# A change to a kernel

A Trainium2 kernel in raw Bass. Each change is traced through the code before it is run; then its result is given, and at the end why.

## The inputs

From the reference program:

~~~python
kernel_name = 'mk_perceiver_d2_seqx_r2_d7f2dc'
~~~

The reference program's inputs, by name, type and shape:

~~~text
x: float32 [1, 512, 512]
ctx_1024: float32 [1, 8192, 512]
mask_S2_ik0: int32 [8192]
L0_xattn_qkv_w: float32 [1536, 512]
L0_xattn_proj_w: float32 [512, 512]
L0_xattn_proj_b: float32 [512]
L0_attn_sin: float32 [2048, 32]
L0_attn_cos: float32 [2048, 32]
L0_attn_decay: float32 [16, 2, 1]
L0_attn_Wq: float32 [512, 512]
L0_attn_Wv: float32 [512, 512]
L0_attn_Wo: float32 [512, 512]
L0_attn_Wg: float32 [512, 512]
L0_attn_ln_g: float32 [512]
L0_attn_ln_b: float32 [512]
L0_ffn_w_gate: float32 [1536, 512]
L0_ffn_w_up: float32 [1536, 512]
L0_ffn_w_down: float32 [512, 1536]
L1_xattn_Wq: float32 [512, 512]
L1_xattn_Wkv: float32 [64, 512]
L1_xattn_Wc: float32 [512, 512]
L1_attn_W_in: float32 [2320, 512]
L1_attn_conv_w: float32 [1280, 4]
L1_attn_conv_b: float32 [1280]
L1_attn_dt_bias: float32 [16]
L1_attn_A_log: float32 [16]
L1_attn_D: float32 [16]
L1_attn_norm_w: float32 [1024]
L1_attn_W_out: float32 [512, 1024]
L1_ffn_w1: float32 [2048, 512]
L1_ffn_conv_w: float32 [2048, 1, 3]
L1_ffn_conv_b: float32 [2048]
L1_ffn_w2: float32 [512, 2048]
~~~

## The kernel

This version passes the check below. Parts that the changes do not touch are left out, as marked.

~~~python
from contextlib import ExitStack
import concourse.bass as bass
from concourse import mybir
F32 = mybir.dt.float32
F16 = mybir.dt.float16
BF16 = mybir.dt.bfloat16
I32 = mybir.dt.int32
U32 = mybir.dt.uint32
ALU = mybir.AluOpType
ACT = mybir.ActivationFunctionType
AX = mybir.AxisListType
RMAX = bass.bass_isa.ReduceOp.max
RADD = bass.bass_isa.ReduceOp.add
P = 128
D = 512
DT = D // P
N = 512
NT = N // P
M = 8192
MT = M // P
CH = 4
NCH = MT // CH
PAIRS = NCH // 2
EPS = 1e-5
ROUND = 12582912.0
FF0 = 1536
F0T = FF0 // P
QB = 32
GU_PIECES = 16
GU_PIECE = 2 * FF0 * D // P // GU_PIECES
ATT_H = 16
DH = D // ATT_H
SSM_H = 16
SSM_P = 64
SSM_I = SSM_H * SSM_P
SSM_N = 128
CONV = SSM_I + 2 * SSM_N
CVT = CONV // P
IT = SSM_I // P
PROJ = 2 * SSM_I + 2 * SSM_N + SSM_H
FF1 = 2048
F1T = FF1 // P
QP = PROJ // 4
W_UP = 64.0
NEG = -1e30
Q_SCALE = float(D // 8) ** -0.5
def layout(v, np):
    def arr(name):
        return np.asarray(v[name])
    def blocks32(w):
        o, i = w.shape
        return w.reshape(o // QB, QB, i // P, P // QB, QB).transpose(3, 1, 2, 0, 4).reshape(P, (i // P) * o)
    def columns(x):
        return x.reshape(-1, P).T
# ... lines 55 to 58 left out
    out = {
# ... lines 60 to 73 left out
        "Wk1T": np.tile(wkv[:DH].T, (1, P // DH)), "Wv1T": np.tile(wkv[DH:].T, (1, P // DH)),
# ... lines 75 to 85 left out
def perceiver_kernel(nc, a, out):
    ctx = ExitStack()
    with ctx:
        def sb(name, shape, dt):
            return ctx.enter_context(nc.sbuf_tensor(name, shape, dt))
        def sem(name):
            return ctx.enter_context(nc.semaphore(name))
        X = sb("X", [P, NT, D], F32)
        XN = sb("XN", [P, NT, D], F32)
        XT = sb("XT", [P, DT, N], F32)
        IDENT = sb("IDENT", [P, P], F32)
        ONES = sb("ONES", [P, P], F32)
        MEANW = sb("MEANW", [P, P], F32)
        UPPER = sb("UPPER", [P, P], F32)
        IDENTB = sb("IDENTB", [P, P], BF16)
        FUTUREB = sb("FUTUREB", [P, P], BF16)
        ZROW = sb("ZROW", [1, D], F16)
        MASKI = sb("MASKI", [P, MT], I32)
        MASK = sb("MASK", [P, MT], F32)
        W_RECIP = sb("W_RECIP", [P, 8], F32)
        W_MEAN = sb("W_MEAN", [P, 2], F32)
        EPSC = sb("EPSC", [P, 1], F32)
        STATS = sb("STATS", [P, NT, 6], F32)
        MV = sb("MV", [P, NT, 2], F32)
        STD = sb("STD", [P, NT], F32)
        RSTD = sb("RSTD", [P, NT], F32)
        COLS = sb("COLS", [P, 64], F32)
        SM = sb("SM", [P, 64], F32)
        arena = sb("arena", [P, 178 * 256], F32)
        PS = ctx.enter_context(nc.psum_tensor("PS", [P, 8, 512], F32))
        def view(at, shape, dt=F32):
            size = 2 if dt in (F16, BF16) else 4
            n = 1
            for s in shape:
                n *= s
            v = arena[:, at // 4:(at + n * size) // 4]
            if dt != F32:
                v = v.bitcast(dt)
            if len(shape) == 1:
                return v
            if len(shape) == 2:
                return v.rearrange("p (a b) -> p a b", a=shape[0])
            return v.rearrange("p (a b c) -> p a b c", a=shape[0], b=shape[1])
        K = 1024
        def marks(*names):
            return {name: n + 1 for n, name in enumerate(names)}
        PE_MARK = marks("s0_turned", "s0_spread", "s0_close", "s0_den", "s1_mean", "s1_var", "s4_dt_psum", "s4_sums", "s5_scale_psum")
        DVE_MARK = marks("s0_mask", "s0_colmax", "s0_o", "s1_rstd", "w_scale", "s3_memidx", "s4_dtb", "s4_dta", "s4_sums_read", "s4_la", "s5_taps", "s5_scale",
                          "s5_out_scale")
        ACT_MARK = marks("s1_std", "s3_mks_hi", "s4_softplus", "s4_ela", "s4_rms")
        POOL_MARK = marks("s0_primed", "const_ready", "s1_wall", "s3_primed", "s3_iota", "s3_ones", "s4_pad", "s4_wout")
# ... lines 137 to 158 left out
        def settle(eng):
            eng.sem_inc(settled, 1)
        def norm_tile(dve, stage, t):
            n = NT * stage + t + 1
            dve.bn_stats(STATS[:, t, :], X[:, t, :]).then_inc(ln_stats, 1)
            dve.wait_ge(ln_stats, n)
            dve.bn_aggr(MV[:, t, :], STATS[:, t, :]).then_inc(ln_var, 1)
            dve.wait_ge(ln_std, n)
            dve.reciprocal(RSTD[:, t:t + 1], STD[:, t:t + 1]).then_inc(ln_rstd, 1)
            dve.wait_ge(ln_rstd, n)
            return dve.tensor_scalar(XN[:, t, :], X[:, t, :], MV[:, t, 0:1], RSTD[:, t:t + 1],
                                     ALU.subtract, ALU.mult)
        def norm_act(act, stage):
            for t in range(NT):
                act.wait_ge(ln_var, NT * stage + t + 1)
                act.activation(STD[:, t:t + 1], MV[:, t, 1:2], ACT.Sqrt, bias=EPSC[:, 0:1]).then_inc(ln_std, 1)
        def add_tile(dve, stage, t, scale=None):
            dve.wait_ge(out_psum, NT * stage + t + 1)
            if scale is None:
                ins = dve.tensor_tensor(X[:, t, :], PS[:, 4 + t, :], X[:, t, :], ALU.add)
            else:
                ins = dve.scalar_tensor_tensor(out=X[:, t, :], in0=PS[:, 4 + t, :], scalar=scale, in1=X[:, t, :],
                                               op0=ALU.mult, op1=ALU.add)
            ins.then_inc(x_done, 1)
            dve.wait_ge(x_done, NT * stage + t + 1)
        def turn_tile(pe, stage, t):
            pe.wait_ge(ln_xn, NT * stage + t + 1)
            for c in range(DT):
                ins = pe.transpose(PS[:, c, t * P:(t + 1) * P], XN[:, t, c * P:(c + 1) * P], IDENT[:, :])
                if t == NT - 1:
                    ins.then_inc(xt_psum, 1)
        def keep_warm(pe, bank, rounds):
            with pe.Fori(0, rounds):
                for _ in range(8):
                    pe.matmul(PS[:, bank, 0:P], IDENT[:, :], ONES[:, :], start=True, stop=True)
        def matmul_split(pe, out, weights, moving, c, n):
            (w_hi, w_lo), (m_hi, m_lo) = weights, moving
            pe.matmul(out, w_hi, m_hi, start=(c == 0), stop=False)
            pe.matmul(out, w_hi, m_lo, start=False, stop=False)
            return pe.matmul(out, w_lo, m_hi, start=False, stop=(c == n - 1))
        def transpose_x_act(act, stage):
            for c in range(DT):
                act.wait_ge(xt_psum, DT * stage + c + 1)
                act.copy(XT[:, c, :], PS[:, c, :]).then_inc(xt_ready, 1)
        class Order:
            def __init__(self, eng, s):
                self.eng, self.s, self.n = eng, s, 0
            def __call__(self, ins):
                self.n += 1
                ins.then_inc(self.s, 1)
                self.eng.wait_ge(self.s, self.n)
            def note(self, ins):
                self.n += 1
                ins.then_inc(self.s, 1)
            def wait(self):
                self.eng.wait_ge(self.s, self.n)
        XT_HI = XT[:, 0:2, :].rearrange("p a b -> p (a b)").bitcast(F16).rearrange("p (c n) -> p c n", c=DT)
        XT_LO = XT[:, 2:4, :].rearrange("p a b -> p (a b)").bitcast(F16).rearrange("p (c n) -> p c n", c=DT)
        def split_x_act(act, stage):
            for c in range(DT):
                act.wait_ge(xt_psum, DT * stage + c + 1)
                act.copy(XT_HI[:, c, :], PS[:, c, :]).then_inc(xt_hi, 1)
        def split_x_dve(dve, before):
            for c in range(DT):
                dve.wait_ge(xt_hi, DT * before + c + 1)
                dve.tensor_tensor(XT_LO[:, c, :], PS[:, c, :], XT_HI[:, c, :], ALU.subtract).then_inc(xt_ready, 1)
        ST = view(0, [MT, N])
        CR = view(128 * K, [2, CH, 512])
        CHI = view(144 * K, [2, CH, 512], F16)
        CLO = view(152 * K, [2, CH, 512], F16)
        QHI = view(160 * K, [DT, N], F16)
        QLO = view(164 * K, [DT, N], F16)
        PHI = view(160 * K, [CH, N], F16)
        PLO = view(172 * K, [CH, N], F16)
        PSUMS = view(164 * K, [N])
        RUNMAX = view(168 * K, [N])
        COLMAX = COLS[:, 4:4 + NT]
        SPREAD = PS[:, 6, :]
        RAW = [XN.rearrange("p a b -> p (a b)")[:, b * GU_PIECE:(b + 1) * GU_PIECE] for b in range(2)]
        GU_BLK = GU_PIECE // QB
        GU_COLS = XN.rearrange("p a b -> p (a b)")[:, 2 * GU_PIECE:2 * GU_PIECE + 5 * GU_BLK].rearrange(
            "p (a b) -> p a b", b=GU_BLK)
        GU_MAX, GU_SC, GU_RC = GU_COLS[:, 0, :], GU_COLS[:, 1:3, :], GU_COLS[:, 3:5, :]
        TURNED = XT.rearrange("p a b -> p (a b)")[:, 0:GU_PIECE]
        OUT_HI = view(170 * K, [2, GU_PIECE], F16)
        OUT_LO = view(173 * K, [2, GU_PIECE], F16)
        WQ = view(0, [DT, D])
        WK = view(8 * K, [DT, D])
        WQK = view(16 * K, [DT, D])
        PROJT = XN
        WVT = XT
        O = view(0, [NT, D])
        Z = view(8 * K, [DT, D])
        BIAS = view(176 * K, [D])
# ... lines 253 to 257 left out
        s2_w = sem("s2_w")
        s2_w_hi = sem("s2_w_hi")
        s2_w_lo = sem("s2_w_lo")
# ... lines 261 to 285 left out
        gu_hi = nc.dram_tensor("gu_hi", [GU_PIECES, P, GU_PIECE], F16).ap()
        gu_lo = nc.dram_tensor("gu_lo", [GU_PIECES, P, GU_PIECE], F16).ap()
        SPILLED = 2 * 16
        ctx_rows = a["ctx"].rearrange("(k j p) c -> k p j c", j=CH, p=P)
        BANKS = 8
        AHEAD_SPLIT = 2
        AHEAD_TILES = CH + 1
        AHEAD_BANK = BANKS
# ... lines 294 to 304 left out
            def chunk_in(c, b):
                sp.wait_ge(s0_hi, c + 1)
                sp.wait_ge(s0_lo, c + 1)
                sp.dma_start(CR[:, b], a["ctxT"][c]).then_inc(s0_chunk[b], 16)
            def gu_in(p, b):
                sp.dma_start(RAW[b], a["ffnGU"][p]).then_inc(s2_raw[b], 16)
            def spill(p, b):
                sp.wait_ge(s2_w_lo, p + 1)
                sp.dma_start(gu_hi[p], OUT_HI[:, b, :]).then_inc(s2_spill[b], 16)
                sp.dma_start(gu_lo[p], OUT_LO[:, b, :]).then_inc(s2_spill[b], 16)
            def row_in(c, b):
                sp.wait_ge(s0_c_hi, c + 1)
                sp.wait_ge(s0_c_lo, c + 1)
                sp.dma_start(CR[:, b], ctx_rows[c]).then_inc(s0_row[b], 16)
# ... lines 319 to 375 left out
            def low(c, b):
                pool.wait_ge(s0_hi, c + 1 + AHEAD_SPLIT)
                settle(pool)
                pool.tensor_tensor(CLO[:, b], CR[:, b], CHI[:, b], ALU.subtract).then_inc(s0_lo, 1)
            def scale_raw(p, b):
                w = RAW[b].rearrange("p (k s) -> p k s", s=QB)
                pool.wait_ge(s2_brc, p + 1)
                pool.tensor_tensor(w, w, GU_RC[:, b, :].unsqueeze(2).to_broadcast([P, GU_BLK, QB]),
                                   ALU.mult).then_inc(s2_scaled, 1)
# ... lines 385 to 400 left out
        def s0_act(act, link):
# ... lines 402 to 409 left out
            def round_raw(p, b):
                act.wait_ge(s2_scaled, p + 1)
                act.activation(RAW[b], RAW[b], ACT.Copy, bias=ROUND).then_inc(s2_rounded, 1)
            def turned_hi(p, half, b):
                act.wait_ge(s2_w, p + 1)
                act.wait_ge(s2_spill[b], (half + 1) * SPILLED)
                settle(act)
                act.activation(OUT_HI[:, b, :], TURNED, ACT.Copy, scale=W_UP).then_inc(s2_w_hi, 1)
            def chunk_hi(c, b, landed):
                act.wait_ge(s0_chunk[b], landed)
                act.wait_ge(s0_scores, (c - 1) * CH + AHEAD_TILES)
                settle(act)
                act.activation(CHI[:, b], CR[:, b], ACT.Copy).then_inc(s0_hi, 1)
            def s0_take(c, half, b):
                for j in range(CH):
                    k = c * CH + j
                    act.wait_ge(s0_scores, k + 1 + AHEAD_TILES)
                    act.activation(ST[:, k, :], PS[:, b * CH + j, :], ACT.Copy).then_inc(s0_copied, 1)
                    if j == 2:
                        turned_hi(c, half, b)
            def s0_row_hi(c, b, landed):
                act.wait_ge(s0_row[b], landed)
                act.wait_ge(s0_pv, (c - 1) * CH + AHEAD_TILES)
                act.activation(CHI[:, b], CR[:, b], ACT.Copy).then_inc(s0_c_hi, 1)
            def s0_weights(c):
                for j in range(CH):
                    k = c * CH + j
                    act.wait_ge(s0_shift, k + 1)
                    act.activation(ST[:, k, :], ST[:, k, :], ACT.Exp).then_inc(s0_exp, 1)
                    act.wait_ge(s0_exp, k + 1)
                    act.wait_ge(s0_pv, k + 2)
                    settle(act)
                    act.activation(PHI[:, j, :], ST[:, k, :], ACT.Copy, scale=MASK[:, bass.ds(k, 1)]).then_inc(s0_p_hi, 1)
            round_raw(0, 0)
            with act.Fori(0, PAIRS - 1) as i:
# ... lines 445 to 450 left out
            act.wait_ge(s0_row[0], 16)
            act.activation(CHI[:, 0], CR[:, 0], ACT.Copy).then_inc(s0_c_hi, 1)
            s0_take(NCH - 1, PAIRS - 1, 1)
            act.wait_ge(dve_marks, DVE_MARK["s0_mask"])
# ... lines 455 to 465 left out
        def s0_dve(dve, link):
# ... lines 467 to 469 left out
            for t in range(NT):
                link(dve.tensor_tensor(X[:, t, :], X[:, t, :], BIAS, ALU.add))
            dve.tensor_scalar(MASK[:, :], MASKI[:, :], 0.0, None, ALU.not_equal).then_inc(dve_marks, 1)
            for c in range(DT):
                dve.wait_ge(s0_q_hi, c + 1)
                dve.scalar_tensor_tensor(out=QLO[:, c, :], in0=PS[:, c, :], scalar=Q_SCALE, in1=QHI[:, c, :],
                                         op0=ALU.mult, op1=ALU.subtract).then_inc(s0_q_lo, 1)
            dve.memset(RUNMAX, -3.0e38).then_inc(s0_max, 1)
            def s0_take_max(c, b, j):
                k = c * CH + j
                dve.wait_ge(s0_copied, k + 1 + AHEAD_BANK)
                dve.wait_ge(s0_max, k + 1 + AHEAD_BANK)
                settle(dve)
                dve.tensor_tensor(RUNMAX, PS[:, b * CH + j, :], RUNMAX, ALU.max).then_inc(s0_max, 1)
            def raw_scales(p, half, b, steps):
                dve.wait_ge(s2_raw[b], half * 16 + 16)
                w = RAW[b].rearrange("p (k s) -> p k s", s=QB)
                dve.tensor_reduce(GU_MAX, w, AX.X, ALU.max, apply_absolute_value=True).then_inc(s2_stepped, 1)
                dve.wait_ge(s2_stepped, steps + 1)
                dve.tensor_scalar(GU_SC[:, b, :], GU_MAX, 1.0 / 7.0, 1e-12, ALU.mult, ALU.max).then_inc(s2_stepped, 1)
                dve.wait_ge(s2_stepped, steps + 2)
                dve.reciprocal(GU_RC[:, b, :], GU_SC[:, b, :]).then_inc(s2_brc, 1)
            def raw_turned(p, b, steps):
                w = RAW[b].rearrange("p (k s) -> p k s", s=QB)
                dve.wait_ge(s2_rounded, p + 1)
                dve.scalar_tensor_tensor(out=w, in0=w, scalar=ROUND,
                                         in1=GU_SC[:, b, :].unsqueeze(2).to_broadcast([P, GU_BLK, QB]),
                                         op0=ALU.subtract, op1=ALU.mult).then_inc(s2_stepped, 1)
                dve.wait_ge(s2_stepped, steps + 1)
                dve.transpose(TURNED, RAW[b]).then_inc(s2_w, 1)
            def turned_lo(p, b):
                dve.wait_ge(s2_w_hi, p + 1)
                dve.scalar_tensor_tensor(out=OUT_LO[:, b, :], in0=TURNED, scalar=W_UP, in1=OUT_HI[:, b, :],
                                         op0=ALU.mult, op1=ALU.subtract).then_inc(s2_w_lo, 1)
            def s0_chunk_max(c, half, b, last=False):
                s0_take_max(c, b, 0)
                if not last:
                    raw_scales(c + 1, half + b, 1 - b, 3 * c + 2)
                s0_take_max(c, b, 1)
                raw_turned(c, b, 3 * c + (2 if last else 4))
                s0_take_max(c, b, 2)
                s0_take_max(c, b, 3)
                turned_lo(c, b)
# ... lines 513 to 525 left out
            def s0_shift_tile(k):
                dve.tensor_tensor(ST[:, k, :], ST[:, k, :], SPREAD, ALU.subtract).then_inc(s0_shift, 1)
            def s0_chunk_low(c, ahead):
                for j in range(CH):
                    k = c * CH + j
                    if ahead:
                        s0_shift_tile(k + CH)
                    dve.wait_ge(s0_p_hi, k + 1)
                    dve.wait_ge(s0_pv, k + 2)
                    settle(dve)
                    dve.scalar_tensor_tensor(out=PLO[:, j, :], in0=ST[:, k, :], scalar=MASK[:, bass.ds(k, 1)],
                                             in1=PHI[:, j, :], op0=ALU.mult, op1=ALU.subtract).then_inc(s0_p_lo, 1)
                    dve.wait_ge(s0_sum, k + 1)
                    dve.tensor_tensor(PSUMS, PSUMS, ST[:, k, :], ALU.add).then_inc(s0_sum, 1)
# ... lines 540 to 641 left out
        RW = view(18 * K, [4, DT, D])
        STATE = view(50 * K, [DT, N])
        SQ = STATE
        Y = view(58 * K, [DT, N])
        GATE = view(66 * K, [DT, N])
        RSTDB = view(74 * K, [N])
        WABS = view(0, [2, 2048])
        LAM, LNG, LNB = SM[:, 0:DT], SM[:, DT:2 * DT], SM[:, 2 * DT:3 * DT]
# ... lines 650 to 657 left out
        def s1_loads(sp):
            for n, name in enumerate(("WvT", "WqT", "WgT", "WoT")):
                sp.dma_start(RW[:, n], a[name].rearrange("(t p) c -> p t c", p=P)).then_inc(w_in[1], 16)
            for dst, name in ((LAM, "lam"), (LNG, "lng"), (LNB, "lnb")):
                sp.dma_start(dst, a[name]).then_inc(w_in[1], 16)
        def s1_pool(pool, link):
            scale_pieces(pool)
            pool.wait_ge(s1_abs, 8)
            pool.partition_all_reduce(COLS[:, 56:64], COLS[:, 48:56], P, RADD).then_inc(pool_marks, 1)
        def s1_act(act, link):
            act.wait_ge(x_done, NT * 1)
# ... lines 669 to 671 left out
            for e in range(DT):
                for r in (2 * e, 2 * e + 1):
                    act.wait_ge(raw_in[r % 2], 16 * (r // 2 + 1))
                    act.activation(WABS[:, r % 2, :], WABS[:, r % 2, :], ACT.Abs,
                                   accum_out=COLS[:, 48 + r:49 + r]).then_inc(s1_abs, 1)
                add_round(act, e)
                if e < DT - 1:
# ... lines 679 to 686 left out
            act.wait_ge(pe_marks, PE_MARK["s1_var"])
            act.activation(RSTDB, PS[:, 5, :], ACT.Sqrt, bias=EPSC[:, 0:1]).then_inc(act_marks, 1)
            norm_act(act, 2)
        def s1_dve(dve, link):
# ... lines 691 to 703 left out
            for e in range(DT):
                dve.tensor_tensor(Y[:, e, :], Y[:, e, :], PS[:, 4, :], ALU.subtract).then_inc(s1_cent, 1)
            dve.wait_ge(act_marks, ACT_MARK["s1_std"])
            dve.reciprocal(RSTDB, RSTDB).then_inc(dve_marks, 1)
# ... lines 708 to 753 left out
        UP = view(0, [F0T, N])
        GT = view(24 * K, [F0T, N])
        SG = view(48 * K, [F0T, N])
        PIECE = FF0
        PIECES = F0T * D // PIECE
        WEIGHTS = GU_PIECES + PIECES
        FRAW = view(76 * K, [PIECES, PIECE])
        NBLK = PIECE // QB
        BSC = view(100 * K, [PIECES, NBLK])
        BRC = view(102 * K + 512, [PIECES, NBLK])
        FWP = view(154 * K, [PIECES, PIECE])
        GU_HI_IN = view(106 * K, [GU_PIECES, GU_PIECE], F16)
        GU_LO_IN = view(130 * K, [GU_PIECES, GU_PIECE], F16)
        GU_HI = view(106 * K, [2, DT, FF0], F16)
        GU_LO = view(130 * K, [2, DT, FF0], F16)
        DNW = view(154 * K, [F0T, D])
        TILE_MAG = SM[:, 40:64].rearrange("p (a b) -> p a b", a=2)
        SLICES = 6
        PER = F0T // SLICES
        AM = COLS[:, 8:13]
        AR = COLS[:, 16:21]
        SC = COLS[:, 24:29]
        SCP = COLS[:, 29:30]
        RC = COLS[:, 32:37]
        s2_scale = sem("s2_scale")
        s2_mag = sem("s2_mag")
        s2_tmag = sem("s2_tmag")
        s2_all = sem("s2_all")
        s2_up_psum = sem("s2_up_psum")
        s2_up = sem("s2_up")
        s2_gt_psum = sem("s2_gt_psum")
        s2_gt = sem("s2_gt")
        s2_gt_r = sem("s2_gt_r")
# ... lines 787 to 789 left out
        s2_sg_r = sem("s2_sg_r")
        s2_hid = sem("s2_hid")
        def s2_loads(sp):
            for p in range(PIECES):
                sp.dma_start(FRAW[:, p, :], a["ffnD"][p]).then_inc(s2_raw[p], 16)
            for s in s2_spill:
                sp.wait_ge(s, (PAIRS + 1) * SPILLED)
            sp.wait_ge(pe_marks, PE_MARK["s0_den"])
            for half in range(2):
                rows = slice(half * GU_PIECES // 2, (half + 1) * GU_PIECES // 2)
                for dst, src in ((GU_HI_IN, gu_hi), (GU_LO_IN, gu_lo)):
                    sp.dma_start(dst[:, rows, :], src[rows].rearrange("n p f -> p n f")).then_inc(w_in[0], 16)
        def requantise(dve, link, p):
            if p < PIECES:
# ... lines 804 to 808 left out
            if p >= 2:
                p -= 2
                w = FRAW[:, p, :].rearrange("p (k s) -> p k s", s=QB)
                dve.wait_ge(s2_rounded, GU_PIECES + p + 1)
                link(dve.scalar_tensor_tensor(out=w, in0=w, scalar=ROUND,
                                              in1=BSC[:, p, :].unsqueeze(2).to_broadcast([P, NBLK, QB]),
                                              op0=ALU.subtract, op1=ALU.mult))
                dve.transpose(FWP[:, p, :], FRAW[:, p, :]).then_inc(s2_w, 1)
        def scale_pieces(pool):
            for p in range(PIECES):
                w = FRAW[:, p, :].rearrange("p (k s) -> p k s", s=QB)
                pool.wait_ge(s2_brc, GU_PIECES + p + 1)
                pool.tensor_tensor(w, w, BRC[:, p, :].unsqueeze(2).to_broadcast([P, NBLK, QB]),
                                   ALU.mult).then_inc(s2_scaled, 1)
        def add_round(act, p):
            act.wait_ge(s2_scaled, GU_PIECES + p + 1)
            act.activation(FRAW[:, p, :], FRAW[:, p, :], ACT.Copy, bias=ROUND).then_inc(s2_rounded, 1)
        def tiles(v, k):
            return v[:, k * PER:(k + 1) * PER, :]
        def s2_pool(pool, link):
            for n in range(5):
                pool.wait_ge(s2_mag, n + 1)
                pool.partition_all_reduce(AR[:, n:n + 1], AM[:, n:n + 1], P, RMAX).then_inc(s2_all, 1)
        def s2_act(act, link):
            split_x_act(act, 2)
            for g in range(F0T):
                act.wait_ge(s2_gt_psum, g + 1)
                act.activation(GT[:, g, :], PS[:, g % 8, :], ACT.Copy, scale=1.0 / W_UP).then_inc(s2_gt, 1)
            def take_up(g):
                act.wait_ge(s2_up_psum, g + 1)
                act.activation(UP[:, g, :], PS[:, (F0T + g) % 8, :], ACT.Copy, scale=1.0 / W_UP).then_inc(s2_up, 1)
            def gate_round(k):
                act.activation(tiles(GT, k), tiles(GT, k), ACT.Copy, scale=RC[:, 1:2], bias=ROUND).then_inc(s2_gt_r, 1)
            def gate_sigmoid(k):
                act.wait_ge(s2_gt_q, k + 1)
                act.activation(tiles(SG, k), tiles(GT, k), ACT.Sigmoid, scale=SC[:, 1:2]).then_inc(s2_sig, 1)
            def sigmoid_round(k):
                act.wait_ge(s2_sig, k + 1)
                act.activation(tiles(SG, k), tiles(SG, k), ACT.Copy, scale=65536.0, bias=ROUND).then_inc(s2_sg_r, 1)
            act.wait_ge(s2_scale, 2)
            gate_round(0)
# ... lines 850 to 861 left out
            for k in range(2):
                act.activation(tiles(GT, k), tiles(GT, k), ACT.Copy, scale=RC[:, 2:3], bias=ROUND).then_inc(s2_gt_r, 1)
            act.wait_ge(s2_scale, 4)
            for k in range(SLICES):
                act.activation(tiles(UP, k), tiles(UP, k), ACT.Copy, scale=RC[:, 3:4], bias=ROUND).then_inc(s2_up_r, 1)
                if k + 2 < SLICES:
                    act.activation(tiles(GT, k + 2), tiles(GT, k + 2), ACT.Copy, scale=RC[:, 2:3],
                                   bias=ROUND).then_inc(s2_gt_r, 1)
            act.wait_ge(s2_scale, 5)
            for k in range(SLICES):
                act.activation(tiles(GT, k), tiles(GT, k), ACT.Copy, scale=RC[:, 4:5], bias=ROUND).then_inc(s2_gt_r, 1)
            norm_act(act, 3)
        def s2_dve(dve, link):
            def scale_of(n, unit=None):
                dve.wait_ge(s2_all, n + 1)
                if unit is not None:
                    link(dve.tensor_scalar(AR[:, n:n + 1], AR[:, n:n + 1], unit, None, ALU.mult))
                link(dve.tensor_scalar(SC[:, n:n + 1], AR[:, n:n + 1], 1.0 / 32767.0, 1e-12, ALU.mult, ALU.max))
                if unit is None:
                    dve.reciprocal(RC[:, n:n + 1], SC[:, n:n + 1]).then_inc(s2_scale, 1)
                else:
                    link(dve.reciprocal(RC[:, n:n + 1], SC[:, n:n + 1]))
                    dve.tensor_scalar(RC[:, n:n + 1], RC[:, n:n + 1], unit, None, ALU.mult).then_inc(s2_scale, 1)
            dve.wait_ge(s2_tmag, NT)
            dve.tensor_reduce(AM[:, 0:1], TILE_MAG[:, 0, 0:NT], AX.X, ALU.max).then_inc(s2_mag, 1)
# ... lines 887 to 889 left out
            for t in range(NT):
                dve.tensor_scalar(XN[:, t, :], XN[:, t, :], ROUND, SC[:, 0:1], ALU.subtract, ALU.mult).then_inc(ln_xn, 1)
            split_x_dve(dve, 0)
            def tile_magnitude(n, v, g, copied):
                dve.wait_ge(copied, g + 1)
                dve.tensor_reduce(TILE_MAG[:, n, g:g + 1], v[:, g, :], AX.X, ALU.max,
                                  apply_absolute_value=True).then_inc(s2_tmag, 1)
            for g in range(F0T):
                tile_magnitude(0, GT, g, s2_gt)
            dve.wait_ge(s2_tmag, NT + F0T)
            dve.tensor_reduce(AM[:, 1:2], TILE_MAG[:, 0, :], AX.X, ALU.max).then_inc(s2_mag, 1)
            scale_of(1)
            def gate_whole(k):
                dve.wait_ge(s2_gt_r, k + 1)
                dve.tensor_scalar(tiles(GT, k), tiles(GT, k), ROUND, None, ALU.subtract).then_inc(s2_gt_q, 1)
            def gated(k):
                dve.wait_ge(s2_sg_r, k + 1)
                link(dve.tensor_scalar(tiles(SG, k), tiles(SG, k), ROUND, 65535.0, ALU.subtract, ALU.min))
                link(dve.scalar_tensor_tensor(out=tiles(GT, k), in0=tiles(SG, k), scalar=1.0 / 65536.0, in1=tiles(GT, k),
                                              op0=ALU.mult, op1=ALU.mult))
                dve.tensor_reduce(TILE_MAG[:, 0, k:k + 1], tiles(GT, k), AX.XY, ALU.max,
                                  apply_absolute_value=True).then_inc(s2_tmag, 1)
# ... lines 912 to 918 left out
            for k in range(1, SLICES):
                gated(k)
                while early < 2 * k - 1:
                    tile_magnitude(1, UP, early, s2_up)
                    early += 1
            dve.wait_ge(s2_tmag, NT + F0T + SLICES + early)
            dve.tensor_reduce(AM[:, 2:3], TILE_MAG[:, 0, 0:SLICES], AX.X, ALU.max).then_inc(s2_mag, 1)
            tile_magnitude(1, UP, early, s2_up)
            scale_of(2, unit=SC[:, 1:2])
            for g in range(early + 1, F0T):
                tile_magnitude(1, UP, g, s2_up)
            dve.wait_ge(s2_tmag, NT + 2 * F0T + SLICES)
            dve.tensor_reduce(AM[:, 3:4], TILE_MAG[:, 1, :], AX.X, ALU.max).then_inc(s2_mag, 1)
            scale_of(3)
            for k in range(SLICES):
                dve.wait_ge(s2_up_r, k + 1)
                link(dve.tensor_scalar(tiles(UP, k), tiles(UP, k), ROUND, None, ALU.subtract))
                dve.wait_ge(s2_gt_r, SLICES + k + 1)
                link(dve.scalar_tensor_tensor(out=tiles(GT, k), in0=tiles(GT, k), scalar=ROUND, in1=tiles(UP, k),
                                              op0=ALU.subtract, op1=ALU.mult))
                dve.tensor_reduce(TILE_MAG[:, 1, k:k + 1], tiles(GT, k), AX.XY, ALU.max,
                                  apply_absolute_value=True).then_inc(s2_tmag, 1)
            dve.wait_ge(s2_tmag, NT + 2 * F0T + 2 * SLICES)
            dve.tensor_reduce(AM[:, 4:5], TILE_MAG[:, 1, 0:SLICES], AX.X, ALU.max).then_inc(s2_mag, 1)
            dve.wait_ge(s2_scale, 4)
            link(dve.tensor_scalar(SCP, SC[:, 2:3], SC[:, 3:4], None, ALU.mult))
            scale_of(4, unit=SCP)
            for k in range(SLICES):
                dve.wait_ge(s2_gt_r, 2 * SLICES + k + 1)
                dve.tensor_scalar(tiles(GT, k), tiles(GT, k), ROUND, SC[:, 4:5], ALU.subtract,
                                  ALU.mult).then_inc(s2_hid, 1)
            for t in range(NT):
                add_tile(dve, 2, t)
                norm_tile(dve, 3, t).then_inc(ln_xn, 1)
        def s2_pe(pe):
            for t in range(NT):
                turn_tile(pe, 2, t)
            for n, psum in enumerate((s2_gt_psum, s2_up_psum)):
                if n == 0:
                    pe.wait_ge(w_in[0], 2 * 16 + 4 * 16)
                for g in range(F0T):
                    at = n * F0T + g
                    if at >= 8:
                        if at - 8 < F0T:
                            pe.wait_ge(s2_gt, at - 7)
                        else:
                            pe.wait_ge(s2_up, at - 7 - F0T)
                    for c in range(DT):
                        if at == 0:
                            pe.wait_ge(xt_ready, DT * 2 + c + 1)
                        cols = slice(g * P, (g + 1) * P)
                        ins = matmul_split(pe, PS[:, at % 8, :], (GU_HI[:, n, c, cols], GU_LO[:, n, c, cols]),
                                           (XT_HI[:, c, :], XT_LO[:, c, :]), c, DT)
                    ins.then_inc(psum, 1)
            pe.wait_ge(s2_w, WEIGHTS)
            for g in range(F0T):
                pe.wait_ge(s2_hid, g // PER + 1)
                for t in range(NT):
                    ins = pe.matmul(PS[:, 4 + t, :], GT[:, g, t * P:(t + 1) * P], DNW[:, g, :],
                                    start=(g == 0), stop=(g == F0T - 1))
                    if g == F0T - 1:
                        ins.then_inc(out_psum, 1)
            for t in range(NT):
                turn_tile(pe, 3, t)
        W12B = view(53 * K, [8, 2048], F16)
        WQ1 = view(86 * K, [DT, D])
        WK1 = view(94 * K, [DT, P])
        WV1 = view(96 * K, [DT, P])
        WC1 = view(98 * K, [DT, D])
# ... lines 988 to 992 left out
        QST = view(37 * K, [ATT_H, N], F16)
        SHIFT = view(146 * K, [DT, 2, N], F16)
        TRAW = view(154 * K, [2048])
        TMID = view(162 * K, [2048])
        TOP8 = view(170 * K, [2, NT, 8])
        IDX8 = view(171 * K, [2, NT, 8], U32)
        TOPV = view(172 * K, [NCH, NT])
        TOPI = view(172 * K + 512, [NCH, NT])
        FROM_END = view(173 * K, [NCH, NT], I32)
        FROM_ENDF = view(173 * K + 512, [NCH, NT])
        BEST = view(174 * K, [NT])
        MEMIDX = view(174 * K + 64, [NT], U32)
        NMAX = view(174 * K + 512, [DT, NT, 4])
        MEM = view(154 * K, [NT, D])
        MEMT = view(162 * K, [DT, N])
        MKS = view(170 * K, [N], F16)
        MVAL = view(171 * K, [NT, DH])
        PT = view(106 * K, [16, N])
        ATTT = view(138 * K, [DT, N])
        DEN = view(154 * K, [N])
        WINH = view(0, [4 * DT, QP], F16)
        WINL = view(18 * K + 512, [4 * DT, QP], F16)
        WINRAW = [XN[:, 2 * b:2 * b + 2, :].rearrange("p a b -> p (a b)")[:, 0:QP] for b in range(2)]
        UNITS = NT * ATT_H
        GROUPS = DT
        PAIRS_G = 2 * NT
        ENTRIES = GROUPS * (PAIRS_G + 1)
        MSHIFT = 64.0
        LAG = 4
# ... lines 1022 to 1052 left out
        def s3_sp(sp):
            sp.wait_ge(s2_w, WEIGHTS)
            sp.dma_start(WQ1, a["Wq1T"].rearrange("(t p) c -> p t c", p=P)).then_inc(w_in[3], 16)
            sp.dma_start(WK1, a["Wk1T"].rearrange("(t p) c -> p t c", p=P)).then_inc(w_in[3], 16)
            sp.dma_start(WV1, a["Wv1T"].rearrange("(t p) c -> p t c", p=P)).then_inc(w_in[3], 16)
            sp.dma_start(WC1, a["Wc1T"].rearrange("(t p) c -> p t c", p=P)).then_inc(w_in[3], 16)
            sp.wait_ge(pool_marks, POOL_MARK["s3_primed"])
            sp.wait_ge(s2_up_psum, F0T)
            with sp.Fori(0, PAIRS) as i:
                for b in range(2):
# ... lines 1063 to 1081 left out
        def shift_entry(g):
            return g * (PAIRS_G + 1) + PAIRS_G
        def s3_pool(pool, link):
# ... lines 1085 to 1090 left out
            pool.sem_inc(pool_marks, 1)
            pool.wait_ge(s2_up_psum, F0T)
            with pool.Fori(0, PAIRS) as i:
                for b in range(2):
# ... lines 1095 to 1099 left out
                    pool.wait_ge(s3_hi, c + 1 + AHEAD_SPLIT)
                    pool.tensor_tensor(CLO3[:, b], CR3[:, b], CHI3[:, b], ALU.subtract).then_inc(s3_lo, 1)
                    pool.wait_ge(s3_win_hi, c + 1)
                    pool.tensor_tensor(WINL[:, c, :], WINRAW[b], WINH[:, c, :], ALU.subtract).then_inc(s3_win_lo, 1)
            pool.wait_ge(x_done, NT * 3)
            pool.iota(FROM_END, pattern=[[-CH * P, NCH], [0, NT]], base=M, channel_multiplier=0).then_inc(pool_marks, 1)
# ... lines 1106 to 1113 left out
        def s3_act(act, link):
# ... lines 1115 to 1118 left out
            with act.Fori(0, PAIRS) as i:
                for b in range(2):
                    c = i * 2 + b
                    act.wait_ge(s3_win[b], i * 16 + 16)
                    act.activation(WINRAW[b], WINRAW[b], ACT.Copy, scale=W_UP).then_inc(s3_win_up, 1)
                    act.wait_ge(s3_win_up, c + 1)
                    act.activation(WINH[:, c, :], WINRAW[b], ACT.Copy).then_inc(s3_win_hi, 1)
            act.wait_ge(s3_q_hi, DT)
            act.wait_ge(s3_q_lo, DT)
# ... lines 1128 to 1134 left out
            act.wait_ge(s3_kv_psum, 1)
            act.activation(MKS[0:96, :], PS[0:96, 4, :], ACT.Copy, scale=float(DH) ** -0.5).then_inc(act_marks, 1)
            def shift_hi(g):
                e = shift_entry(g)
                act.wait_ge(s3_entry, e + 1)
                act.activation(SHIFT[0:4, g, 0, :], PS[0:4, 2 * (e % 2), :], ACT.Copy,
                               scale=1.0 / MSHIFT).then_inc(s3_row_hi, 1)
            shift_hi(0)
            for n in range(UNITS):
# ... lines 1144 to 1150 left out
        def s3_dve(dve, link):
            for e in range(DT):
                dve.wait_ge(s3_q_hi, e + 1)
                dve.tensor_tensor(QLO3[:, e, :], PS[:, 4 + e, :], QHI3[:, e, :], ALU.subtract).then_inc(s3_q_lo, 1)
            with dve.Fori(0, PAIRS) as i:
                for b in range(2):
# ... lines 1157 to 1170 left out
                    if b == 0:
# ... lines 1172 to 1174 left out
                        dve.wait_ge(s3_clip, i + 2)
                        dve.tensor_scalar(TMID, TMID, -1.0, ROUND, ALU.max, ALU.add).then_inc(s3_whole, 1)
                        dve.wait_ge(s3_whole, i + 1)
                        dve.tensor_scalar(W12B[:, i, :], TMID, ROUND, None, ALU.subtract).then_inc(s3_tern, 1)
            dve.wait_ge(pool_marks, POOL_MARK["s3_iota"])
            link(dve.tensor_copy(FROM_ENDF, FROM_END))
# ... lines 1181 to 1187 left out
            dve.scalar_tensor_tensor(out=MKS[64:96, :], in0=PS[64:96, 4, :], scalar=float(DH) ** -0.5,
                                     in1=MKS[64:96, :], op0=ALU.mult, op1=ALU.subtract).then_inc(s3_kv, 1)
            def take_max(e):
                g, i = e // (PAIRS_G + 1), e % (PAIRS_G + 1)
                dve.wait_ge(s3_entry, e + 1)
                bank = 2 * (e % 2)
                dve.tensor_reduce(NMAX[:, g, i // 2, 2 * (i % 2):2 * (i % 2) + 2], PS[:, bank:bank + 2, :], AX.X, ALU.max,
                                  negate=True).then_inc(s3_taken[e % 2], 1)
            def shift_lo(g):
                e = shift_entry(g)
                dve.wait_ge(s3_row_hi, g + 1)
                dve.scalar_tensor_tensor(out=SHIFT[0:4, g, 1, :], in0=PS[0:4, 2 * (e % 2), :], scalar=1.0 / MSHIFT,
                                         in1=SHIFT[0:4, g, 0, :], op0=ALU.mult, op1=ALU.subtract
                                         ).then_inc(s3_taken[e % 2], 1)
# ... lines 1202 to 1288 left out
            def shifted(n):
                g, m, j = n // 16, (n // 4) % 4, n % 4
                if n % 16 == 0:
                    pe.wait_ge(s3_qst, 12 * 16 + 32 * (g + 1))
                if n >= 2:
                    pe.wait_ge(s3_p, n - 1)
                pe.matmul(PS[:, 4 + n % 2, :], MKS[0:98, m * P:(m + 1) * P], QST[0:98, 4 * g + j, :],
                          start=True, stop=True).then_inc(s3_logits, 1)
            def values():
                for t in range(NT):
                    for c in range(DT):
                        ins = pe.matmul(PS[:, 7, t * DH:(t + 1) * DH], MEMT[:, c, t * P:(t + 1) * P], WV1[:, c, 0:DH],
                                        start=(c == 0), stop=(c == DT - 1))
                ins.then_inc(s3_kv_psum, 1)
# ... lines 1303 to 1343 left out
        WIN_HI = view(0, [DT, PROJ], F16)
        WIN_LO = view(18 * K + 512, [DT, PROJ], F16)
        WOUT = view(37 * K, [IT, D])
        XBC = view(85 * K, [CVT, N + 3])
        CV = view(106 * K, [CVT, N])
        ZG = view(127 * K, [NT, SSM_I])
        YS = view(143 * K, [NT, SSM_I])
        DTX = view(85 * K, [SSM_I + SSM_P])
        WDTX = view(90 * K, [SSM_I])
        DECAY = view(94 * K, [SSM_H, P])
        BNAT = view(163 * K, [P])
        HS = view(102 * K, [SSM_I])
        TMP = view(159 * K, [SSM_I])
        YT_HI = view(106 * K, [IT, N], F16)
        YT_LO = view(114 * K, [IT, N], F16)
        WOUT_HI = view(0, [IT, D], F16)
        WOUT_LO = view(8 * K, [IT, D], F16)
        SMALL = 164 * K
        CONVW = view(SMALL, [CVT, 4])
        CONVB = view(SMALL + 256, [CVT])
        DTB = view(SMALL + 512, [SSM_H])
        ALOG = view(SMALL + 768, [SSM_H])
        SSMD = view(SMALL + 1024, [SSM_H])
        NORMW = view(SMALL + 1280, [IT])
        DTV = view(SMALL + 1536, [NT, SSM_H])
        DTA = view(SMALL + 1792, [NT, SSM_H])
        DTVA = view(SMALL + 1536, [2 * NT, SSM_H])
        SUMS = view(SMALL + 3584, [2, NT, SSM_H])
        DTE = view(SMALL + 2048, [NT, SSM_H])
        LA = view(SMALL + 4096, [3, NT, SSM_H])
        ELA = view(SMALL + 5120, [3, NT, SSM_H])
        NLA = view(SMALL + 2304, [NT, SSM_H])
        MS = view(SMALL + 3072, [NT])
        RMS = view(SMALL + 3328, [NT])
# ... lines 1378 to 1401 left out
        def heads(v, n=SSM_H):
            return v.rearrange("p (h c) -> p h c", h=n)
        def s4_loads(sp):
            sp.dma_start(WOUT, a["WoutT"].rearrange("(t p) c -> p t c", p=P)).then_inc(w_in[4], 16)
        def s4_sp(sp):
            sp.wait_ge(x_done, NT * 4)
            for dst, name in ((CONVW, "convw"), (CONVB, "convb"), (NORMW, "normw")):
                sp.dma_start(dst, a[name]).then_inc(small_in, 16)
            for dst, name in ((DTB, "dtb"), (ALOG, "alog"), (SSMD, "ssmd")):
                sp.dma_start(dst, a[name].partition_broadcast(P)).then_inc(small_in, 16)
# ... lines 1412 to 1654 left out
        CO = view(122 * K, [F1T, N])
        HQ = view(154 * K, [F1T, N], F16)
        FCW = view(0, [F1T, 3])
        FCB = view(1 * K, [F1T])
        FCWS = view(2 * K, [F1T, 3])
        MAGS = view(3 * K, [F1T, NT])
        H_BANKS = 6
        TURN_LAG = 3
        LAST = 4
        XCL = COLS[:, 0:4]
        XSC = COLS[:, 4:8]
        XUNIT = COLS[:, 8:12]
        HCL = COLS[:, 12:16]
        HSC = COLS[:, 16:20]
        OSC = COLS[:, 20:24]
# ... lines 1670 to 1678 left out
        def s5_sp(sp):
            sp.wait_ge(x_done, NT * 5)
            sp.dma_start(FCW, a["fconvw"]).then_inc(small_in, 16)
            sp.dma_start(FCB, a["fconvb"]).then_inc(small_in, 16)
        def s5_pool(pool, link):
            for g in range(F1T):
                pool.wait_ge(s5_rounded, g + 1)
                pool.tensor_scalar(HQ[:, g, :], CO[:, g, :], 1.0, -ROUND, ALU.mult, ALU.add).then_inc(s5_hq, 1)
# ... lines 1687 to 1700 left out
        def quantise_row_tile(dve, link, t):
            link(norm_tile(dve, 5, t))
            link(dve.tensor_reduce(XCL[:, t:t + 1], XN[:, t, :], AX.X, ALU.max, apply_absolute_value=True))
            link(dve.tensor_scalar(XCL[:, t:t + 1], XCL[:, t:t + 1], 1e-5, None, ALU.max))
            link(dve.reciprocal(XSC[:, t:t + 1], XCL[:, t:t + 1]))
            link(dve.tensor_scalar(XSC[:, t:t + 1], XSC[:, t:t + 1], 127.0, None, ALU.mult))
            link(dve.tensor_scalar(XN[:, t, :], XN[:, t, :], XSC[:, t:t + 1], ROUND, ALU.mult, ALU.add))
            link(dve.tensor_scalar(XUNIT[:, t:t + 1], XCL[:, t:t + 1], 1.0 / 127.0, None, ALU.mult))
            dve.tensor_scalar(XN[:, t, :], XN[:, t, :], ROUND, XUNIT[:, t:t + 1], ALU.subtract, ALU.mult).then_inc(ln_xn, 1)
# ... lines 1710 to 1782 left out
        def _(sp):
            for part in (s0_sp, s3_sp, s4_sp, s5_sp):
                part(sp)
            for t in range(NT):
                sp.wait_ge(x_done, NT * 5 + t + 1)
                sp.dma_start(out[t * P:(t + 1) * P, :], X[:, t, :]).then_inc(out_done, 16)
            sp.wait_ge(out_done, 16 * NT)
        @block.gpsimd
        def _(pool):
            link = Order(pool, pool_order)
            setup_pool(pool, link)
            for part in (s0_pool, s1_pool, s2_pool, s3_pool, s4_pool, s5_pool):
                part(pool, link)
        @block.scalar
        def _(act):
            link = Order(act, act_order)
            act.wait_ge(pool_marks, POOL_MARK["const_ready"])
            for part in (s0_act, s1_act, s2_act, s3_act, s4_act, s5_act):
                part(act, link)
        @block.vector
        def _(dve):
            link = Order(dve, dve_order)
            dve.wait_ge(x_in, 16)
            dve.wait_ge(pool_marks, POOL_MARK["const_ready"])
            for part in (s0_dve, s1_dve, s2_dve, s3_dve, s4_dve, s5_dve):
                part(dve, link)
        @block.tensor
        def _(pe):
            pe.wait_ge(pool_marks, POOL_MARK["const_ready"])
            for part in (s0_pe, s1_pe, s2_pe, s3_pe, s4_pe, s5_pe):
                part(pe)
def kernel(**inputs):
# ... lines 1815 to 1820 left out
    for name, value in layout(inputs, np).items():
        value = np.ascontiguousarray(value)
        arrays[f"in_{name}"] = value
        aps[name] = nc.dram_tensor(f"in_{name}", value.shape, mb.dt.from_np(value.dtype), kind="ExternalInput").ap()
    out = nc.dram_tensor("out_latents", (N, D), F32, kind="ExternalOutput").ap()
# ... lines 1826 to 1829 left out
~~~

## The check

Each version is built for the chip and then run in the instruction-level simulator with its race detector on. The run must end, and the outputs must be finite and agree with the reference within bounds. A version can fail by a data race, a semaphore race, a deadlock, NaN or inf, wrong values, a read of memory that it has not written, or a refusal by the build. The simulator fills memory that was never written with NaN and refuses most reads of bytes that still belong to an earlier tile. The race detector takes semaphore waits and drains, with what follows from them, as order. Queue order serves between TensorE's matmuls and transposes, except in the row-tile case below; on another engine it does not order a compute instruction's write after an earlier compute instruction's read, whatever the distance. It also counts as data races, when nothing orders them, two engines on one PSUM bank and 32-partition quadrant, reads included; two matmuls from different row tiles of one tiling mode into one bank and quadrant; and two Pool instructions in which different Q7 cores both read or both write the same 16 partitions, the cores being counted from each operand's start partition. A wait on an engine's compute instruction covers its earlier compute instructions. Most reads of SBUF or PSUM bytes last written under another tensor's name are refused, padding included.

## Change 1, to the kernel above

~~~diff
--- before.py
+++ after.py
@@ -766,7 +766,13 @@
         GU_LO_IN = view(130 * K, [GU_PIECES, GU_PIECE], F16)
         GU_HI = view(106 * K, [2, DT, FF0], F16)
         GU_LO = view(130 * K, [2, DT, FF0], F16)
-        DNW = view(154 * K, [F0T, D])
+        GROUP = PIECE // D
+        DN_HI = view(72 * K, [PIECES, GROUP, D], F16)
+        DN_LO = [XN.rearrange("p a b -> p (a b)").bitcast(F16).rearrange("p (g n) -> p g n", n=D)[:, p * GROUP:(p + 1) * GROUP, :]
+                 for p in range(2)]
+        DN_LO += [view(154 * K + p * 3 * K, [GROUP, D], F16) for p in range(2)]
+        HID_HI = view(48 * K, [F0T, N], F16)
+        HID_LO = view(60 * K, [F0T, N], F16)
         TILE_MAG = SM[:, 40:64].rearrange("p (a b) -> p a b", a=2)
         SLICES = 6
         PER = F0T // SLICES
@@ -774,6 +780,7 @@
         AR = COLS[:, 16:21]
         SC = COLS[:, 24:29]
         SCP = COLS[:, 29:30]
+        HUNIT = COLS[:, 30:31]
         RC = COLS[:, 32:37]
         s2_scale = sem("s2_scale")
         s2_mag = sem("s2_mag")
@@ -834,6 +841,10 @@
             for g in range(F0T):
                 act.wait_ge(s2_gt_psum, g + 1)
                 act.activation(GT[:, g, :], PS[:, g % 8, :], ACT.Copy, scale=1.0 / W_UP).then_inc(s2_gt, 1)
+                if g < PIECES:
+                    act.wait_ge(s2_w, WEIGHTS)
+                    act.activation(DN_HI[:, g].rearrange("p a b -> p (a b)"), FWP[:, g, :], ACT.Copy,
+                                   scale=W_UP).then_inc(s2_w_hi, 1)
             def take_up(g):
                 act.wait_ge(s2_up_psum, g + 1)
                 act.activation(UP[:, g, :], PS[:, (F0T + g) % 8, :], ACT.Copy, scale=1.0 / W_UP).then_inc(s2_up, 1)
@@ -870,6 +881,8 @@
             act.wait_ge(s2_scale, 5)
             for k in range(SLICES):
                 act.activation(tiles(GT, k), tiles(GT, k), ACT.Copy, scale=RC[:, 4:5], bias=ROUND).then_inc(s2_gt_r, 1)
+                act.wait_ge(s2_gt_r, 2 * SLICES + k + 1)
+                act.activation(tiles(HID_HI, k), tiles(GT, k), ACT.Copy, bias=-ROUND).then_inc(s2_sg_r, 1)
             norm_act(act, 3)
         def s2_dve(dve, link):
             def scale_of(n, unit=None):
@@ -896,6 +909,13 @@
                                   apply_absolute_value=True).then_inc(s2_tmag, 1)
             for g in range(F0T):
                 tile_magnitude(0, GT, g, s2_gt)
+                if g < PIECES:
+                    dve.wait_ge(s2_w_hi, GU_PIECES + g + 1)
+                    if g >= 2:
+                        dve.wait_ge(s2_w_lo, GU_PIECES + 1)
+                    dve.scalar_tensor_tensor(out=DN_LO[g].rearrange("p a b -> p (a b)"), in0=FWP[:, g, :], scalar=W_UP,
+                                             in1=DN_HI[:, g].rearrange("p a b -> p (a b)"),
+                                             op0=ALU.mult, op1=ALU.subtract).then_inc(s2_w_lo, 1)
             dve.wait_ge(s2_tmag, NT + F0T)
             dve.tensor_reduce(AM[:, 1:2], TILE_MAG[:, 0, :], AX.X, ALU.max).then_inc(s2_mag, 1)
             scale_of(1)
@@ -943,12 +963,13 @@
             dve.wait_ge(s2_scale, 4)
             link(dve.tensor_scalar(SCP, SC[:, 2:3], SC[:, 3:4], None, ALU.mult))
             scale_of(4, unit=SCP)
+            link(dve.tensor_scalar(HUNIT, SC[:, 4:5], 1.0 / W_UP, None, ALU.mult))
             for k in range(SLICES):
-                dve.wait_ge(s2_gt_r, 2 * SLICES + k + 1)
-                dve.tensor_scalar(tiles(GT, k), tiles(GT, k), ROUND, SC[:, 4:5], ALU.subtract,
-                                  ALU.mult).then_inc(s2_hid, 1)
-            for t in range(NT):
-                add_tile(dve, 2, t)
+                dve.wait_ge(s2_sg_r, SLICES + k + 1)
+                dve.scalar_tensor_tensor(out=tiles(HID_LO, k), in0=tiles(GT, k), scalar=ROUND, in1=tiles(HID_HI, k),
+                                         op0=ALU.subtract, op1=ALU.subtract).then_inc(s2_hid, 1)
+            for t in range(NT):
+                add_tile(dve, 2, t, scale=HUNIT)
                 norm_tile(dve, 3, t).then_inc(ln_xn, 1)
         def s2_pe(pe):
             for t in range(NT):
@@ -970,12 +991,13 @@
                         ins = matmul_split(pe, PS[:, at % 8, :], (GU_HI[:, n, c, cols], GU_LO[:, n, c, cols]),
                                            (XT_HI[:, c, :], XT_LO[:, c, :]), c, DT)
                     ins.then_inc(psum, 1)
-            pe.wait_ge(s2_w, WEIGHTS)
+            pe.wait_ge(s2_w_lo, WEIGHTS)
             for g in range(F0T):
                 pe.wait_ge(s2_hid, g // PER + 1)
+                w_hi, w_lo = DN_HI[:, g // GROUP, g % GROUP, :], DN_LO[g // GROUP][:, g % GROUP, :]
                 for t in range(NT):
-                    ins = pe.matmul(PS[:, 4 + t, :], GT[:, g, t * P:(t + 1) * P], DNW[:, g, :],
-                                    start=(g == 0), stop=(g == F0T - 1))
+                    rows = slice(t * P, (t + 1) * P)
+                    ins = matmul_split(pe, PS[:, 4 + t, :], (HID_HI[:, g, rows], HID_LO[:, g, rows]), (w_hi, w_lo), g, F0T)
                     if g == F0T - 1:
                         ins.then_inc(out_psum, 1)
             for t in range(NT):
~~~

### Trace

**Step 1. Hunks in order.**
- Views: `DNW` goes; `GROUP`, `DN_HI` (72K), `DN_LO` (two pieces in `XN`, two at 154K and 157K), `HID_HI` (48K), `HID_LO` (60K) come.
- `HUNIT = COLS[:, 30:31]`.
- `s2_act`, gate loop: for g<4, wait `s2_w`, write `DN_HI`, increment `s2_w_hi`.
- `s2_act`, last loop: wait `s2_gt_r`, write `HID_HI`, increment `s2_sg_r`.
- `s2_dve`, gate loop: for g<4, wait `s2_w_hi` (and `s2_w_lo` for g>=2), write `DN_LO[g]`, increment `s2_w_lo`.
- `s2_dve`, tail: `HUNIT`, `HID_LO` with `s2_hid`, `add_tile(..., scale=HUNIT)`.
- `s2_pe`: wait `s2_w_lo`; three fp16 matmuls per (g, t) into banks 4..7.

**Step 2. Shapes.** `PIECES` = 12*512/1536 = 4, `GROUP` = 3. `DN_HI` is 4*3*512*2 = 12K, so 72K..84K. `XN` is 2048 fp32 = 4096 fp16 = 8 rows of 512; p=0 takes rows 0..2, p=1 rows 3..5, inside it. `DN_LO[2]` is 154K..157K, `DN_LO[3]` 157K..160K. `HID_HI` is 48K..60K, `HID_LO` 60K..72K. The old `DNW` row g was flat elements g*512 of `FWP`; now piece g//3, row g%3 gives the same: g=0 is (0,0), g=7 is (2,1), g=11 is (3,2). Nothing passes the 178K arena.

**Step 3. Does `DN_HI` overwrite live data?** It lies over `RSTDB` (74K..76K), part of `GATE` (66K..74K), `FRAW[0]` (76K..82K) and 2K of `FRAW[1]`. ACT writes after `act.wait_ge(s2_w, WEIGHTS)`, 20 = 16 + 4 transposes, so every `FRAW` read on DVE is complete. Stage 1 buffers end before stage 2's `XN` is made, and `s2_gt_psum` 1 follows that. The `WQ1` load begins at 86K, above 84K. The order is by semaphore.

**Step 4. `DN_LO[2]` and `[3]` inside `FWP[0]` (154K..160K).** Both readers of `FWP[0]` must be done: ACT's `DN_HI[:, 0]` and DVE's `DN_LO[0]`. At g=2 DVE waits `s2_w_hi` 19, which covers ACT pieces 0..2, then `s2_w_lo` 17, which is `DN_LO[0]` complete after 16 increments from `turned_lo`. At g=3 the waits are 20 and 17. `FWP[2]` and `FWP[3]` start at 166K and are untouched. DVE's own read of `FWP` after its transpose is ordered through ACT's wait on `s2_w`.

**Step 5. `DN_LO[0]` and `[1]` in `XN`: are the stage 2 transposes finished?** DVE writes after `tile_magnitude(0, GT, 0, s2_gt)`, whose `wait_ge(s2_gt, 1)` follows ACT's wait on `s2_gt_psum` 1. PE issued those matmuls after all `turn_tile(pe, 2, t)`, and completes in order. So the transposes no longer read `XN`.
Is it overwritten too early? `norm_tile(dve, 3, 0)` writes `XN[:, 0, :]` after `out_psum` 9, raised on g=11, t=0. Rows 0..5 are read for g=0..5, across all t, earlier in PE order; g=11 for t=1..3 reads `DN_LO[3]` at 157K. That closes it for DVE.
`WINRAW` in `XN` is loaded by hidden lines of `s3_sp`. ACT reads `WINRAW` only after `norm_act(act, 3)`; a load placed before stage 3's norm would be overwritten by that norm, so a correct loop loads it after stage 3's transposes. The hidden wait itself is not claimed.

**Step 6. `HID_HI` and `HID_LO` over `SG` (48K..72K).** The last readers of `SG` are DVE's linked `gated` instructions and ACT's in-place rounding. ACT writes `HID_HI` after `s2_scale` 5, a later DVE instruction. DVE's `HID_LO` comes after the linked reads were waited for, and ACT's `SG` work was waited for through `s2_sg_r`. `W12B` (53K..85K) overlaps `HID_*` and `DN_HI`, but DVE writes it in `s3_dve`, after `add_tile(2, 3)` waited for `out_psum` 12, all down matmuls. `QST` (37K..53K) carries the stage 3 queries, which depend on that sum; its exact writer is left out.

**Step 7. Tail counts.** `s2_gt_r`: 6 + 6 + 6. ACT at k=0 waits 13, k=3 waits 16, k=5 waits 18, each met by the increment just issued. `s2_sg_r`: 6 sigmoid rounds, then 7..12; DVE waits 7, 10, 12. `s2_hid` still reaches 6, and PE waits g//2+1, 1..6. `s2_w_lo` reaches 16+4 = 20 = `WEIGHTS`. Each semaphore has one incrementing engine, so no other increment can meet a wait. `s2_w_hi` is likewise ACT alone.

**Step 8. Could the new waits form a cycle?** ACT at g=0 waits for `s2_w` 20; the rounds it depends on are in `s1_act`. The calls of `requantise` are left out; no printed `s2_dve` line makes one. DVE at g waits for ACT's `DN_HI[g]`; ACT at g+1 waits only for PE. PE at bank reuse waits for `s2_gt`, which ACT raises independently of DVE. No cycle appears in the printed lines.

**Step 9. Values.** After rounding, `GT` = ROUND + q, |q| up to about 32767. ACT computes fp32 q, written as fp16, below 65504. `HID_LO` = q - hi, an integer of at most 8, exact. Weights are 64w split the same way; only lo*lo is dropped, near 2^-22 relative. PSUM holds 64*sum(q*w). `scale_of(4, unit=SCP)` leaves `SC[:, 4]` as the full dequantisation factor, since `unit` multiplied `AR` first and `RC` afterwards. `HUNIT` = SC4/64 restores the old product. It is linked before `add_tile` reads it.

**Step 10. Legality and PSUM.** The matmul operands are fp16 [128,128] and [128,512], one bank. `start` is true only at g=0's first product, one group per bank, `stop` on the last at g=11. `add_tile` has one PSUM input, and its other operands start at partition 0. ACT `Copy` takes an immediate bias already in this code. Banks 4..7 were emptied before `s2_hid` 1, since the `UP` magnitudes precede `scale_of(3)`. `COLS` column 30 lies between `SCP` (29) and `RC` (32). The `XN` bitcast stays the same tensor, so no name changes.

**Step 11. RAW to PE.** `HID_HI` reaches PE through `s2_sg_r` then `s2_hid`; `DN_HI` through `s2_w_hi` then `s2_w_lo`. Both are transitive waits. `TRAW` at 154K overlaps `DN_LO[2]` and `[3]`; its guard is left out.

**Step 12. Weighing.** No fault was found. The riskiest new access is `DN_LO[2]`/`[3]` over `FWP[0]`, closed by `dve.wait_ge(s2_w_lo, GU_PIECES + 1)` together with the `s2_w_hi` wait; next is `DN_LO[0]` in `XN` against `norm_tile(3, 0)`, closed by `out_psum` with g as the outer loop. The left-out stage 3 prefetch is the remaining doubt. The forecast is a pass.

Verdict before the run: it passes the check (chance of passing: 85 in 100).

### Result

The version passed the check.

## Why change 1 passed

A near version failed with a data race:

~~~text
RaceCondition: Single-core race (core 0)
WRITE(arena) without proper synchronization with prior op READ(arena) which is DVE instruction #487, but this WRITE is only synchronized with DVE instructions through #485.
Prior Instruction I-2594 : DVE TensorScalarPtr wait:S[s2_w_hi]>=17 out=[dt.float16@XN_set:[[4096, 128], [1, 1536]]] in=[dt.float32@arena_set+39424:[[45568, 128], [1, 1536]], 64, dt.float16@arena_set+36864:[[91136, 128], [1, 1536]]] op0=AluOpType.mult reverse0=False op1=AluOpType.subtract reverse1=False apply_transpose=False is_tensor_scalar_addr=False is_scalar_tensor_tensor=True is_tensor_tensor_scan=False negate_second_output=False  update:S[s2_w_lo]++1
[cut]
~~~

From that version to this one:

~~~diff
--- before.py
+++ after.py
@@ -912,4 +912,6 @@
                 if g < PIECES:
                     dve.wait_ge(s2_w_hi, GU_PIECES + g + 1)
+                    if g >= 2:
+                        dve.wait_ge(s2_w_lo, GU_PIECES + 1)
                     dve.scalar_tensor_tensor(out=DN_LO[g].rearrange("p a b -> p (a b)"), in0=FWP[:, g, :], scalar=W_UP,
                                              in1=DN_HI[:, g].rearrange("p a b -> p (a b)"),
~~~

The easiest place to break is the reuse of `FWP[:, 0]` (154K to 160K) by `DN_LO[2]` (154K to 157K) and `DN_LO[3]` (157K to 160K). The same engine reads `FWP[:, 0]` to make `DN_LO[0]`. The check's rule decides: on an engine other than TensorE, queue order does not order a compute instruction's write after an earlier compute instruction's read.

The near version's message shows this. Prior instruction I-2594 waits `s2_w_hi>=17`, writes 1536 fp16 elements of `XN`, reads fp32 arena offset 39424 (39424 * 4 = 154K) and increments `s2_w_lo`. That is the `DN_LO[0]` instruction, DVE #487. The later write was synchronised only through DVE #485. The message does not print that write; it is likely `DN_LO[2]` at g=2.

The wait on `s2_w_hi` does not help, because ACT's `DN_HI` writes follow the transposes through `s2_w`, not `DN_LO[0]`. The differing lines add, for g >= 2, `dve.wait_ge(s2_w_lo, GU_PIECES + 1)`, that is 17: 16 from `turned_lo` plus the one from `DN_LO[0]`. Only DVE raises that semaphore, so 17 means #487 is complete. ACT's own read of `FWP[:, 0]` is covered by the `s2_w_hi` wait of 19 at g=2.

On a chip. No chip run of this version is shown, and a pass in the simulator leaves that open.

The trace in hindsight. The forecast was right. Step 4 decided it: it found the overlap and closed it with both waits, 19 and 17.

One false phrase, in step 8: `s2_gt`, "which ACT raises independently of DVE". From the second increment on, ACT raises it after `act.wait_ge(s2_w, WEIGHTS)`, and DVE transposes make those 20 increments. The outcome stands, since the run ended without deadlock.

The result settles, for the simulator, the doubts left on left-out lines: the `WINRAW` load guard (step 5), the `QST` writer (step 6), the `requantise` calls (step 8) and the `TRAW` guard (step 11).

To carry over. When a change places a new output over a buffer that an earlier instruction of the same non-TensorE engine reads, check that a semaphore wait or a drain covers that very reader (a wait on a later compute instruction of that engine covers it too), since waits on another engine may cover only older instructions.
